# Sharing the base-score addition of the attention steps between GpSimd and VectorE, with the vector, GpSimd and row-load loops unrolled

A Trainium2 kernel in raw Bass, reviewed for correctness before it was run.

## The reference

~~~python
import numpy as np
import jax
import jax.numpy as jnp
def _softmax(x, axis=-1):
    return jax.nn.softmax(x, axis=axis)
def _gelu(x):
    return jax.nn.gelu(x, approximate=True)
def _silu(x):
    return jax.nn.silu(x)
def _sigmoid(x):
    return jax.nn.sigmoid(x)
def _layernorm(x, axis=-1, eps=1e-05):
    m = jnp.mean(x, axis=axis, keepdims=True)
    v = jnp.var(x, axis=axis, keepdims=True)
    return (x - m) / jnp.sqrt(v + eps)
def _scatter_add(tgt, idx, src, axis=0):
    return tgt.at[idx].add(src)
def _segment_sum(src, seg, n):
    return jax.ops.segment_sum(src, seg, n)
kernel_name = 'mk_gnn_ffn_d1_gnn_r8_beac92'
def setup_inputs(seed: int=0):
    np.random.seed(seed)
    _w = jnp.asarray
    def _rec_inputs():
        import jax
        import jax.numpy as jnp
        _gk = jax.random.key(seed)
        x = -0.0001126 + 1 * jax.random.normal(jax.random.fold_in(_gk, 1), (1250, 768), jnp.float32)
        _s = jax.random.randint(jax.random.fold_in(_gk, 2), (20000,), 0, 1250, jnp.int32)
        _d = jax.random.randint(jax.random.fold_in(_gk, 3), (20000,), 0, 1250, jnp.int32)
        _loop = jnp.arange(1250, dtype=jnp.int32)
        src = jnp.concatenate([_s, _d, _loop])
        dst = jnp.concatenate([_d, _s, _loop])
        _o = jnp.argsort(dst, stable=True)
        src = src[_o]
        dst = dst[_o]
        return (x, src, dst)
    x, src, dst = _rec_inputs()
    def _L0_gnn_setup():
        import jax, jax.numpy as jnp
        import numpy as np
        N_NODES = 1250
        NEG_SLOPE = 0.2
        EPS = 1e-16
        def gat_layer(x, W, att_src, att_dst, bias, src, dst, heads, out_ch, concat):
            n = x.shape[0]
            h = (x @ W.T).reshape(n, heads, out_ch)
            a_src = jnp.einsum('nhc,hc->nh', h, att_src)
            a_dst = jnp.einsum('nhc,hc->nh', h, att_dst)
            e = a_src[src] + a_dst[dst]
            e = jax.nn.leaky_relu(e, NEG_SLOPE)
            m = jax.ops.segment_max(e, dst, num_segments=n)
            ex = jnp.exp(e - m[dst])
            denom = jax.ops.segment_sum(ex, dst, num_segments=n)
            alpha = ex / (denom[dst] + EPS)
            msg = alpha[:, :, None] * h[src]
            out = jax.ops.segment_sum(msg, dst, num_segments=n)
            if concat:
                out = out.reshape(n, heads * out_ch)
            else:
                out = out.mean(axis=1)
            return out + bias
        key = jax.random.key(seed)
        ks = jax.random.split(key, 12)
        x = jax.random.normal(ks[0], (N_NODES, 768), dtype=jnp.float32)
        edge_index = jax.random.randint(ks[1], (2, 20000), 0, N_NODES, dtype=jnp.int64)
        s1 = 1.0 / np.sqrt(768.0)
        W1 = jax.random.normal(ks[2], (8 * 128, 768), dtype=jnp.float32) * s1
        att_src1 = jax.random.normal(ks[3], (8, 128), dtype=jnp.float32) * (1.0 / np.sqrt(128.0))
        att_dst1 = jax.random.normal(ks[4], (8, 128), dtype=jnp.float32) * (1.0 / np.sqrt(128.0))
        b1 = jnp.zeros((8 * 128,), dtype=jnp.float32)
        s2 = 1.0 / np.sqrt(1024.0)
        W2 = jax.random.normal(ks[5], (1 * 768, 1024), dtype=jnp.float32) * s2
        att_src2 = jax.random.normal(ks[6], (1, 768), dtype=jnp.float32) * (1.0 / np.sqrt(768.0))
        att_dst2 = jax.random.normal(ks[7], (1, 768), dtype=jnp.float32) * (1.0 / np.sqrt(768.0))
        b2 = jnp.zeros((768,), dtype=jnp.float32)
        return {'x': x, 'edge_index': edge_index, 'W1': W1, 'att_src1': att_src1, 'att_dst1': att_dst1, 'b1': b1, 'W2': W2, 'att_src2': att_src2, 'att_dst2': att_dst2, 'b2': b2}
    _L0_gnn_all = _L0_gnn_setup()
    _L0_gnn_in = {k: v for k, v in _L0_gnn_all.items() if k in ('W1', 'att_src1', 'att_dst1', 'b1', 'W2', 'att_src2', 'att_dst2', 'b2')}
    del _L0_gnn_all
    def _L0_ffn_setup():
        import jax, jax.numpy as jnp
        import numpy as np
        key = jax.random.key(seed)
        ks = jax.random.split(key, 6)
        B, N, D, E, S, H = (4, 512, 768, 4, 1024, 384)
        sc = lambda d: 1.0 / np.sqrt(d)
        return {'x': jax.random.normal(ks[0], (B, N, D), dtype=jnp.float32), 'phi': jax.random.normal(ks[1], (E, S, D), dtype=jnp.float32) * sc(D), 'w1': jax.random.normal(ks[2], (E, D, H), dtype=jnp.float32) * sc(D), 'b1': jnp.zeros((E, H), dtype=jnp.float32), 'w2': jax.random.normal(ks[3], (E, H, D), dtype=jnp.float32) * sc(H), 'b2': jnp.zeros((E, D), dtype=jnp.float32)}
    _L0_ffn_all = _L0_ffn_setup()
    _L0_ffn_in = {k: v for k, v in _L0_ffn_all.items() if k in ('phi', 'w1', 'b1', 'w2', 'b2')}
    del _L0_ffn_all
    return {'x': x, 'src': src, 'dst': dst, 'L0_gnn_W1': _L0_gnn_in['W1'], 'L0_gnn_att_src1': _L0_gnn_in['att_src1'], 'L0_gnn_att_dst1': _L0_gnn_in['att_dst1'], 'L0_gnn_b1': _L0_gnn_in['b1'], 'L0_gnn_W2': _L0_gnn_in['W2'], 'L0_gnn_att_src2': _L0_gnn_in['att_src2'], 'L0_gnn_att_dst2': _L0_gnn_in['att_dst2'], 'L0_gnn_b2': _L0_gnn_in['b2'], 'L0_ffn_phi': _L0_ffn_in['phi'], 'L0_ffn_w1': _L0_ffn_in['w1'], 'L0_ffn_b1': _L0_ffn_in['b1'], 'L0_ffn_w2': _L0_ffn_in['w2'], 'L0_ffn_b2': _L0_ffn_in['b2']}
def reference(x, src, dst, L0_gnn_W1, L0_gnn_att_src1, L0_gnn_att_dst1, L0_gnn_b1, L0_gnn_W2, L0_gnn_att_src2, L0_gnn_att_dst2, L0_gnn_b2, L0_ffn_phi, L0_ffn_w1, L0_ffn_b1, L0_ffn_w2, L0_ffn_b2):
    import jax
    import jax.numpy as jnp
    def _L0_gnn_ref(x, edge_index, W1, att_src1, att_dst1, b1, W2, att_src2, att_dst2, b2):
        import jax, jax.numpy as jnp
        import numpy as np
        N_NODES = 1250
        NEG_SLOPE = 0.2
        EPS = 1e-16
        def gat_layer(x, W, att_src, att_dst, bias, src, dst, heads, out_ch, concat):
            n = x.shape[0]
            h = (x @ W.T).reshape(n, heads, out_ch)
            a_src = jnp.einsum('nhc,hc->nh', h, att_src)
            a_dst = jnp.einsum('nhc,hc->nh', h, att_dst)
            e = a_src[src] + a_dst[dst]
            e = jax.nn.leaky_relu(e, NEG_SLOPE)
            m = jax.ops.segment_max(e, dst, num_segments=n)
            ex = jnp.exp(e - m[dst])
            denom = jax.ops.segment_sum(ex, dst, num_segments=n)
            alpha = ex / (denom[dst] + EPS)
            msg = alpha[:, :, None] * h[src]
            out = jax.ops.segment_sum(msg, dst, num_segments=n)
            if concat:
                out = out.reshape(n, heads * out_ch)
            else:
                out = out.mean(axis=1)
            return out + bias
        src, dst = (edge_index[0], edge_index[1])
        h = gat_layer(x, W1, att_src1, att_dst1, b1, src, dst, heads=8, out_ch=128, concat=True)
        h = jax.nn.relu(h)
        out = gat_layer(h, W2, att_src2, att_dst2, b2, src, dst, heads=1, out_ch=768, concat=True)
        return out
    def _L0_ffn_ref(x, phi, w1, b1, w2, b2):
        import jax, jax.numpy as jnp
        import numpy as np
        logits = jnp.einsum('bnd,esd->bnes', x, phi)
        B, N, E, S = logits.shape
        dispatch = jax.nn.softmax(logits, axis=1)
        combine = jax.nn.softmax(logits.reshape(B, N, E * S), axis=-1).reshape(B, N, E, S)
        slots = jnp.einsum('bnd,bnes->besd', x, dispatch)
        h = jax.nn.gelu(jnp.einsum('besd,edh->besh', slots, w1) + b1[None, :, None, :])
        y = jnp.einsum('besh,ehd->besd', h, w2) + b2[None, :, None, :]
        out = jnp.einsum('besd,bnes->bnd', y, combine)
        return out
    edge_index = jnp.stack([src, dst])
    x = x + _L0_gnn_ref(_layernorm(x, axis=-1), edge_index, L0_gnn_W1, L0_gnn_att_src1, L0_gnn_att_dst1, L0_gnn_b1, L0_gnn_W2, L0_gnn_att_src2, L0_gnn_att_dst2, L0_gnn_b2)
    x = x + _L0_ffn_ref(_layernorm(x, axis=-1)[None], L0_ffn_phi, L0_ffn_w1, L0_ffn_b1, L0_ffn_w2, L0_ffn_b2)[0]
    return x
_drawn_inputs = setup_inputs
def setup_inputs(seed=0):
    import zlib
    import numpy as np
    out = dict(_drawn_inputs(seed))
    spreads = {'L0_gnn_b1': (0.0, 0.1),
     'L0_gnn_b2': (0.0, 0.1),
     'L0_ffn_b1': (0.0, 0.1),
     'L0_ffn_b2': (0.0, 0.1)}
    factors = {'L0_gnn_att_dst1': 8.0, 'L0_gnn_att_src2': 8.0, 'L0_gnn_att_dst2': 8.0}
    for name, (base, spread) in spreads.items():
        noise = np.random.default_rng([zlib.crc32(name.encode()), seed]).standard_normal(out[name].shape)
        drawn = base * np.exp(spread * noise) if base else spread * noise
        out[name] = jnp.asarray(drawn.astype(out[name].dtype))
    for name, factor in factors.items():
        out[name] = (out[name] * factor).astype(out[name].dtype)
    return out
~~~

## The kernel before

This version passed the check below.

Parts that the change does not touch are left out, as marked.

~~~python
import math
import numpy as np
import concourse.bass as bass
from concourse import mybir
F32 = mybir.dt.float32
F16 = mybir.dt.float16
I32 = mybir.dt.int32
ALU = mybir.AluOpType
ACT = mybir.ActivationFunctionType
AX_X = mybir.AxisListType.X
ds = bass.ds
P = 128
N = 1250
NT = -(-N // P)
NP = NT * P
E = 41250
BLOCK = 3
EB = -(-E // (P * BLOCK))
ET = EB * BLOCK
D = 768
KD = D // P
HEADS = 8
C1 = HEADS * P
KC = C1 // P
EXPERTS = 4
SLOTS = 1024
HID = 384
KH = HID // P
ST = EXPERTS * SLOTS // P
STE = SLOTS // P
HALF = N // 2
BANK = 512
CHUNKS = ((0, 512), (512, 512), (1024, N - 1024))
CHUNKS_PADDED = ((0, 512), (512, 512), (1024, NP - 1024))
NO_NODE = 4095
MASK = 1e30
TINY = 1e-16
S_NORM = 256.0
S_WEIGHT = 1024.0
S_ACT = 32.0
S_PROB = 4096.0
S_COMB = 1.0
# ... lines 43 to 70 left out
def build(nc, x, edges, w1t, att1, gb1, w2t, att2, gb2, phi, fw1, fb1, fw2, fb2, out):
    mem = Memory(nc)
    taken = []
    def sem(name):
        taken.append(nc.alloc_semaphore(name=name))
# ... lines 76 to 82 left out
    scratch = {
        "a1": nc.dram_tensor("a1_rows", [HEADS * NT, P], F32).ap(),
        "a2": nc.dram_tensor("a2_rows", [NT, P], F32).ap(),
        "row_max": nc.dram_tensor("row_max_rows", [NT, P], F32).ap(),
        "logits": nc.dram_tensor("logits_t", [ST, P, N], F32).ap(),
        "x1": nc.dram_tensor("x1", [NP, D], F32).ap(),
# ... lines 89 to 109 left out
    mem.at = temps
    attend(nc, mem, sem, const, "gat1", HEADS, P, ln_c, h, nad1, scratch["a1"], gb1, turned=h1t)
    mem.at = after_h1t
    z = [mem(f"z_{q}", [P, NT, D], F16) for q in ("hi", "lo")]
# ... lines 114 to 116 left out
    mem.at = temps
    attend(nc, mem, sem, const, "gat2", 1, D, ln_c, z, nad2, scratch["a2"], gb2,
           residual=x, stored=scratch["x1"])
    new_part()
    mem.at = base
    x2t = [mem(f"x2t_{q}", [P, KD, NP], F16) for q in ("hi", "lo")]
    xw_at = mem.at
# ... lines 124 to 137 left out
    dispatch(nc, mem, sem, const, x2t, xw, phi, fb1, running_max, hid, scratch["logits"])
    mem.at = base
    comb = [mem(f"comb_{q}", [P, EXPERTS * KH, NP], F16) for q in ("hi", "lo")]
    end_comb = mem.at
# ... lines 142 to 157 left out
def constants(nc, mem, sem):
# ... lines 159 to 164 left out
    filled, made = sem("const_filled"), sem("const_made")
    with nc.Block() as block:
        @block.gpsimd
        def _(eng):
# ... lines 169 to 172 left out
            eng.memset(zeros[:, :], 0.0).then_inc(made, 1)
            eng.iota(iota[:, :], [[1, NP]], base=0, channel_multiplier=0,
                     allow_small_or_imprecise_dtypes=True).then_inc(made, 1)
            eng.wait_ge(filled, 2)
            eng.affine_select(out=ident[:, :], in_=ident[:, :], compare_op=ALU.not_equal, fill=1.0,
                              base=0, pattern=[[-1, P]], channel_multiplier=1).then_inc(made, 1)
            eng.affine_select(out=picks[:, :, :], in_=picks[:, :, :], compare_op=ALU.not_equal,
                              fill=1.0, base=0, pattern=[[1, EXPERTS], [-1, EXPERTS]],
                              channel_multiplier=0).then_inc(made, 1)
            eng.wait_ge(made, 6)
    return {"ident": ident, "picks": picks, "one": one, "eps": eps, "iota": iota, "zeros": zeros}
def norm_and_turn(nc, mem, sem, const, name, rows, turned, weights, stored_weights, in_weights):
    xs = mem("xs", [P, NT, D], F32)
# ... lines 186 to 196 left out
    with nc.psum_tensor(f"{name}_ps", [P, 2, 2 * BANK], F32) as ps, nc.Block() as block:
# ... lines 198 to 253 left out
def node_products(nc, mem, sem, const, xt, wf, in_wt, att1, h, nad, a_rows):
# ... lines 255 to 266 left out
    with (
        nc.psum_tensor("np_h", [P, 2, 2 * BANK], F32) as hp,
        nc.psum_tensor("np_t", [P, BANK], F32) as tp,
        nc.Block() as block,
    ):
# ... lines 272 to 278 left out
        def _(eng):
            def tile(t, u):
                at_least(eng, h_lo, t - 1)
                at_least(eng, weighted_ready, t - 1)
                for k in range(KD):
                    if isinstance(t, int) and t == 0:
                        eng.wait_ge(wt_lo, k + 1)
                    for c in range(2):
# ... lines 287 to 292 left out
            tile(1, 1)
            with eng.Fori(1, NT // 2) as pair:
                for u in range(2):
                    tile(2 * pair + u, u)
            eng.wait_ge(a_read, 1)
            eng.transpose(tp[0:HEADS * NT, 0:P], a_src[:, :, :].rearrange("p h t -> p (h t)"),
                          const["ident"][:, :]).then_inc(at_done, 1)
        @block.scalar
        def _(eng):
            for k in range(KD):
                eng.wait_ge(in_wt[k], 16)
                eng.activation(wt[0][:, k, :], wf[:, k, :], ACT.Copy, scale=S_WEIGHT).then_inc(wt_hi, 1)
            with eng.Fori(0, NT // 2) as pair:
                for u in range(2):
                    t = 2 * pair + u
                    eng.wait_ge(h_done, t + 1)
                    eng.activation(h[0][:, ds(t, 1), :], hp[:, u, :], ACT.Copy, scale=to_act)\
# ... lines 310 to 313 left out
        def _(eng):
# ... lines 315 to 319 left out
            for t in range(NT):
# ... lines 321 to 329 left out
                eng.tensor_reduce(a_all[:, t, :], weighted[:, :, :].rearrange("p s (h c) -> p (s h) c", c=P),
                                  AX_X, ALU.add).then_inc(a_done, 1)
            eng.wait_ge(a_done, NT)
            un = 1.0 / (S_NORM * S_WEIGHT)
# ... lines 334 to 339 left out
def count_edges(nc, mem, sem, const, edges, ln_c):
    RING = 3
# ... lines 342 to 373 left out
    with (
        nc.psum_tensor("ce_c", [P, 2, 3 * BANK], F32) as cp,
        nc.psum_tensor("ce_t", [P, BANK], F32) as tp,
        nc.Block() as block,
    ):
# ... lines 379 to 388 left out
        def edge_block(k, shift):
            return nc.s_assert_within(k + shift, 0, EB - 1, skip_runtime_bounds_check_because=(
                "the bounds are clamped to the blocks of edges"))
        @block.gpsimd
        def _(eng):
            eng.iota(up[:, :], [[1, EB], [0, BLOCK]], base=1, channel_multiplier=0,
                     allow_small_or_imprecise_dtypes=True).then_inc(iotas, 1)
            eng.iota(down[:, :], [[-1, EB], [0, BLOCK]], base=EB, channel_multiplier=0,
                     allow_small_or_imprecise_dtypes=True).then_inc(iotas, 1)
            eng.iota(tiles[:, :], [[1, NT]], base=0, channel_multiplier=0,
                     allow_small_or_imprecise_dtypes=True).then_inc(iotas, 1)
            eng.wait_ge(iotas, 3)
        @block.vector
        def _(eng):
# ... lines 403 to 427 left out
            eng.tensor_scalar(r[:, 0, :], tp[0:1, P + NT:P + 2 * NT], -1.0, float(EB),
                              ALU.mult, ALU.add).then_inc(rows, 1)
            eng.wait_ge(rows, 1)
            eng.tensor_scalar(r[:, 0, :], r[:, 0, :], float(EB - 1), None, ALU.min)\
               .then_inc(rows, 1)
            eng.wait_ge(rows, 2)
            eng.tensor_scalar(r[:, 1, :], r[:, 0, :], 1.0, None, ALU.add).then_inc(rows, 1)
            eng.wait_ge(rows, 3)
            eng.tensor_tensor(r[:, 1, :], r[:, 1, :], tp[0:1, P:P + NT], ALU.max).then_inc(rows, 1)
# ... lines 437 to 439 left out
            eng.wait_ge(rows, 6)
            eng.tensor_tensor_scan(r[:, 4, :], r[:, 3, :], r[:, 2, :], 0.0, ALU.mult, ALU.add)\
               .then_inc(rows, 1)
            eng.wait_ge(rows, 7)
# ... lines 444 to 449 left out
            def finish(j):
# ... lines 451 to 455 left out
                if j >= 1:
                    eng.wait_ge(out_ready, j)
                eng.tensor_scalar(penalty[:, :], c, 1.0, 1.0, ALU.min, ALU.subtract)\
                   .then_inc(pen_ready, 1)
                eng.wait_ge(pen_ready, j + 1)
                eng.wait_ge(ln_ready, j + 1)
                eng.scalar_tensor_tensor(ln_c[:, j, :], penalty[:, :], MASK, lns[:, :],
                                         ALU.mult, ALU.add).then_inc(out_ready, 1)
            for j, first, last, shift in spans(eng):
                with eng.Fori(first, last) as k:
                    eng.wait_ge(free, k + 1)
                    block_at = edge_block(k, shift) * BLOCK
                    slot = (k % RING) * BLOCK
                    for i in range(BLOCK):
                        eng.tensor_scalar(one_src[:, ds(slot + i, 1), :], const["iota"][:, :],
                                          src[:, ds(block_at + i, 1)], None, ALU.is_equal)\
                           .then_inc(src_ready, 1)
# ... lines 473 to 477 left out
        def _(eng):
# ... lines 479 to 484 left out
            for j, first, last, shift in spans(eng):
                with eng.Fori(first, last) as k:
                    eng.wait_ge(free, k + 1)
                    block_at = edge_block(k, shift) * BLOCK
                    slot = (k % RING) * BLOCK
                    for i in range(BLOCK):
                        eng.activation(apart[:, ds(k % 2, 1), i, :], const["iota"][:, j * P:(j + 1) * P],
                                       ACT.Abs, bias=minus_dst[:, ds(block_at + i, 1)])\
                           .then_inc(apart_ready, 1)
                    eng.wait_ge(apart_ready, k * BLOCK + BLOCK)
                    eng.activation(one_dst[:, ds(slot, BLOCK), :], apart[:, ds(k % 2, 1), :, :],
                                   ACT.Relu, bias=const["one"][:, 0:1], scale=-1.0).then_inc(dst_ready, 1)
                if j >= 1:
# ... lines 498 to 500 left out
        def _(eng):
            zeros = const["zeros"]
            eng.wait_ge(prep, 5)
            eng.transpose(tp[0:2 * NT, 0:P], ends[:, :], const["ident"][:, :]).then_inc(ends_turned, 1)
            eng.wait_ge(top_ready, 1)
            eng.transpose(tp[0:1, P:P + 2 * NT], top[:, :], const["ident"][0:2 * NT, 0:2 * NT])\
               .then_inc(top_turned, 1)
            eng.matmul(cp[:, 0, 0:P], zeros[:, 0:P], zeros[:, 0:P], start=True, stop=True)\
               .then_inc(free, RING)
            for j, first, last, shift in spans(eng):
                if j >= 2:
                    eng.wait_ge(out_ready, j - 1)
                for a, n in CHUNKS_PADDED:
                    eng.matmul(cp[:, j % 2, a:a + n], zeros[:, 0:P], zeros[:, 0:n],
                               start=True, stop=False, skip_group_check=True)
                with eng.Fori(first, last) as k:
                    eng.wait_ge(src_ready, k * BLOCK + BLOCK)
                    eng.wait_ge(dst_ready, k + 1)
                    slot = (k % RING) * BLOCK
                    for i in range(BLOCK):
                        for a, n in CHUNKS_PADDED:
                            mm = eng.matmul(cp[:, j % 2, a:a + n], one_dst[:, ds(slot + i, 1), :],
                                            one_src[:, ds(slot + i, 1), a:a + n],
                                            start=False, stop=False, skip_group_check=True)
                    mm.then_inc(free, 1)
                for a, n in CHUNKS_PADDED:
                    mm = eng.matmul(cp[:, j % 2, a:a + n], zeros[:, 0:P], zeros[:, 0:n],
                                    start=False, stop=True, skip_group_check=True)
                mm.then_inc(count_done, 1)
def attend(nc, mem, sem, const, name, heads, width, ln_c, h, nad, a_rows, bias, turned=None,
           residual=None, stored=None):
    steps = heads * NT
    s_row = mem("s_row", [P, 2, NP], F32)
    relus = mem("relus", [P, 2, NP], F32)
    base = mem("base", [P, 2, NP], F32)
    q = mem("q", [P, 2, NP], F32)
    pt = [mem(f"pt_{x}", [P, 2, NT, P], F16) for x in ("hi", "lo")]
    top = mem("top", [P, 2], F32)
    neg_top = mem("neg_top", [P, 2], F32)
    gate = mem("gate", [P, 2], F32)
    den = mem("den", [P, 4], F32)
    scaled = mem("scaled", [P, 2], F32)
    factor = mem("factor", [P, 2], F32)
    rows = mem("rows", [P, 2, width], F32)
    bias_all = mem("bias_all", [P, heads * width], F32)
    in_bias, bias_ready = sem(f"{name}_in_bias"), sem(f"{name}_bias")
    in_s = sem(f"{name}_in_s")
    relu_ready, base_ready, q_ready = sem(f"{name}_relu"), sem(f"{name}_base"), sem(f"{name}_q")
    neg_ready, p_ready = sem(f"{name}_neg"), sem(f"{name}_p")
    pt_turned, hi_ready, lo_ready = sem(f"{name}_ptt"), sem(f"{name}_hi"), sem(f"{name}_lo")
    out_done, scaled_ready, factor_ready = (
        sem(f"{name}_out"), sem(f"{name}_scaled"), sem(f"{name}_factor"))
    rows_ready, rows_turned = sem(f"{name}_rows"), sem(f"{name}_rows_t")
    th_ready, tl_ready = sem(f"{name}_th"), sem(f"{name}_tl")
    in_x, sum_ready, saved = [sem(f"{name}_in_x{i}") for i in range(2)], sem(f"{name}_sum"), [
        sem(f"{name}_saved{i}") for i in range(2)]
    xs = mem("res", [P, 2, width], F32) if residual is not None else None
    out_scale = S_ACT if turned else 1.0
    with (
        nc.psum_tensor(f"{name}_pt", [P, 2, 3 * BANK], F32) as tp,
        nc.psum_tensor(f"{name}_o", [P, 2, BANK], F32) as op,
        nc.Block() as block,
    ):
        def run(eng, step):
            rolled(eng, step, -1, 5, steps - 1, steps + 3)
        def valid(k):
            return not isinstance(k, int) or 0 <= k < steps
        def head_tile(k):
            return k // NT, k % NT
        @block.sync
        def _(eng):
            eng.dma_start(bias_all[:, :], bias.to_broadcast([P, heads * width])).then_inc(in_bias, 16)
            def load_s(head, slot):
                at_least(eng, in_s, 16 * head)
                at_least(eng, relu_ready, (head - 1) * NT)
                at_least(eng, base_ready, (head - 1) * NT)
                eng.dma_start(s_row[:, slot, :].rearrange("p (t n) -> p t n", t=NT),
                              a_rows[ds(head * NT, NT), :].unsqueeze(0).to_broadcast([P, NT, P]))\
                   .then_inc(in_s, 16)
            for head in range(min(heads, 2)):
                load_s(head, head)
            if heads > 2:
                with eng.Fori(1, heads // 2) as pair:
                    for slot in range(2):
                        load_s(2 * pair + slot, slot)
            if residual is not None:
                def load_x(k):
                    eng.dma_start(xs[:, k % 2, :], residual[k * P:(k + 1) * P, :])\
                       .then_inc(in_x[k % 2], 16)
                load_x(0)
                load_x(1)
                for k in range(steps):
                    eng.wait_ge(rows_ready, k + 1)
                    eng.dma_start(stored[k * P:(k + 1) * P, :], rows[:, k % 2, :])\
                       .then_inc(saved[k % 2], 16)
                    if k + 2 < steps:
                        load_x(k + 2)
                for u in range(2):
                    eng.wait_ge(saved[u], 16 * (steps // 2))
        @block.gpsimd
        def _(eng):
            def step(k, u):
                if valid(k + 1):
                    w = (u + 1) % 2
                    head, j = head_tile(k + 1)
                    eng.wait_ge(in_s, 16 * (head + 1))
                    at_least(eng, q_ready, k)
                    eng.tensor_tensor(base[:, w, :], s_row[:, ds(head % 2, 1), :],
                                      ln_c[:, ds(j, 1), :], ALU.add).then_inc(base_ready, 1)
            run(eng, step)
        @block.scalar
        def _(eng):
            eng.wait_ge(in_bias, 16)
            eng.activation(bias_all[:, :], bias_all[:, :], ACT.Copy, scale=out_scale)\
               .then_inc(bias_ready, 1)
            def step(k, u):
                w = (u + 1) % 2
                if valid(k + 1):
                    head, j = head_tile(k + 1)
                    eng.wait_ge(in_s, 16 * (head + 1))
                    at_least(eng, q_ready, k)
                    eng.activation(relus[:, w, :], s_row[:, ds(head % 2, 1), :], ACT.Relu,
                                   bias=nad[:, ds(k + 1, 1)], scale=-0.8).then_inc(relu_ready, 1)
                if valid(k):
                    eng.wait_ge(neg_ready, k + 1)
                    at_least(eng, factor_ready, k - 1)
                    eng.activation(q[:, u, :], q[:, u, :], ACT.Exp, bias=neg_top[:, u:u + 1],
                                   accum_out=den[:, u:u + 1]).then_inc(p_ready, 1)
                if turned and valid(k - 3):
                    head, j = head_tile(k - 3)
                    eng.wait_ge(rows_turned, k - 2)
                    eng.activation(turned[0][:, ds(head, 1), ds(j * P, P)],
                                   op[:, w, P:2 * P], ACT.Relu).then_inc(th_ready, 1)
                if valid(k - 1):
                    eng.wait_ge(pt_turned, k)
                    at_least(eng, out_done, k - 2)
                    eng.activation(pt[0][:, w, :, :].rearrange("p t n -> p (t n)"),
                                   tp[:, w, 0:NP], ACT.Copy, scale=S_PROB).then_inc(hi_ready, 1)
            run(eng, step)
        @block.vector
        def _(eng):
            eng.wait_ge(bias_ready, 1)
            def step(k, u):
                w = (u + 1) % 2
                if valid(k + 1):
                    eng.wait_ge(relu_ready, k + 2)
                    eng.wait_ge(base_ready, k + 2)
                    at_least(eng, pt_turned, k)
                    eng.memset(gate[:, w:w + 1], 0.0)
                    eng.tensor_tensor_reduce(q[:, w, :], relus[:, w, :], base[:, w, :], 1.0, -MASK / 2,
                                             ALU.add, ALU.max, top[:, w:w + 1]).then_inc(q_ready, 1)
                    eng.wait_ge(q_ready, k + 2)
                    at_least(eng, p_ready, k)
                    eng.tensor_scalar(neg_top[:, w:w + 1], top[:, w:w + 1], -1.0, None, ALU.mult)\
                       .then_inc(neg_ready, 1)
                if turned and valid(k - 3):
                    head, j = head_tile(k - 3)
                    eng.wait_ge(th_ready, k - 2)
                    eng.scalar_tensor_tensor(turned[1][:, ds(head, 1), ds(j * P, P)],
                                             op[:, w, P:2 * P], 0.0,
                                             turned[0][:, ds(head, 1), ds(j * P, P)],
                                             ALU.max, ALU.subtract).then_inc(tl_ready, 1)
                if valid(k - 1):
                    eng.wait_ge(hi_ready, k)
                    eng.scalar_tensor_tensor(pt[1][:, w, :, :].rearrange("p t n -> p (t n)"),
                                             tp[:, w, 0:NP], S_PROB,
                                             pt[0][:, w, :, :].rearrange("p t n -> p (t n)"),
                                             ALU.mult, ALU.subtract).then_inc(lo_ready, 1)
                if valid(k - 2):
                    rows_out(k - 2, u)
                if valid(k):
                    eng.wait_ge(p_ready, k + 1)
                    eng.tensor_scalar(scaled[:, u:u + 1], den[:, u:u + 1], S_PROB * S_ACT / out_scale,
                                      TINY, ALU.mult, ALU.add).then_inc(scaled_ready, 1)
                    eng.wait_ge(scaled_ready, k + 1)
                    at_least(eng, rows_ready, k - 1)
                    eng.reciprocal(factor[:, u:u + 1], scaled[:, u:u + 1]).then_inc(factor_ready, 1)
            def rows_out(k, u):
                eng.wait_ge(out_done, k + 1)
                eng.wait_ge(factor_ready, k + 1)
                head, _ = head_tile(k)
                if turned:
                    at_least(eng, rows_turned, k - 1)
                    eng.scalar_tensor_tensor(rows[:, u, :], op[:, u, 0:P], factor[:, u:u + 1],
                                             bias_all[:, ds(head * P, P)], ALU.mult, ALU.add)\
                       .then_inc(rows_ready, 1)
                else:
                    if isinstance(k, int):
                        eng.wait_ge(in_x[u], 16 * (k // 2 + 1))
                    else:
                        eng.wait_ge(in_x[u], 16 * ((k - u) // 2 + 1))
                    if not isinstance(k, int) or k >= 2:
                        eng.wait_ge(saved[u], 16 * ((k - u) // 2))
                    eng.tensor_tensor(rows[:, u, :], xs[:, u, :], bias_all[:, :], ALU.add)\
                       .then_inc(sum_ready, 1)
                    eng.wait_ge(sum_ready, k + 1)
                    half = D // 2
                    eng.scalar_tensor_tensor(rows[:, u, :].rearrange("p (c n) -> p c n", c=2),
                                             op[:, :, 0:half], factor[:, u:u + 1],
                                             rows[:, u, :].rearrange("p (c n) -> p c n", c=2),
                                             ALU.mult, ALU.add).then_inc(rows_ready, 1)
            run(eng, step)
        @block.tensor
        def _(eng):
            def step(k, u):
                w = (u + 1) % 2
                if valid(k):
                    eng.wait_ge(p_ready, k + 1)
                    at_least(eng, lo_ready, k - 1)
                    for t in range(NT):
                        mm = eng.transpose(tp[:, u, t * P:(t + 1) * P], q[:, u, t * P:(t + 1) * P],
                                           const["ident"][:, :])
                    mm.then_inc(pt_turned, 1)
                if turned and valid(k - 2):
                    eng.wait_ge(rows_ready, k - 1)
                    eng.transpose(op[:, u, P:2 * P], rows[:, u, :], const["ident"][:, :])\
                       .then_inc(rows_turned, 1)
                if valid(k - 1):
                    head, _ = head_tile(k - 1)
                    eng.wait_ge(lo_ready, k)
                    at_least(eng, tl_ready if turned else rows_ready, k - 2 if turned else k - 1)
                    for t in range(NT):
                        for g in range(2 if not turned else 1):
                            cols = min(width, D // 2)
                            place = op[:, g if not turned else w, 0:cols]
                            at = head * P if turned else g * cols
                            mm = split_product(eng, place, [x[:, w, t, :] for x in pt],
                                               [x[:, t, ds(at, cols)] for x in h],
                                               t == 0, t == NT - 1)
                    mm.then_inc(out_done, 1)
            run(eng, step)
def second_products(nc, mem, sem, const, h1t, w2t, att2, z, nad, a_rows):
    G = D // 2
    wf = mem("wf", [P, KC, D], F32)
    wt = [mem(f"wt_{q}", [P, KC, D], F16) for q in ("hi", "lo")]
    att = mem("att", [P, 2, D], F32)
    junk = mem("junk", [P, 2, G], F32)
    a = mem("a", [P, 2, NT], F32)
    a_turned = mem("a_turned", [NT, P], F32)
    PARTS = 4
# ... lines 741 to 745 left out
    with (
        nc.psum_tensor("sp_z", [P, 2, 2 * BANK], F32) as zp,
        nc.psum_tensor("sp_t", [P, BANK], F32) as tp,
        nc.Block() as block,
    ):
        def banks(u):
            return zp[:, u, :].rearrange("p (c n) -> p c n", c=2)[:, :, 0:G]
        def pairs(x, t):
            return x[:, ds(t, 1), :].rearrange("p a (c n) -> p (a c) n", c=2)
        @block.sync
        def _(eng):
# ... lines 757 to 765 left out
        def _(eng):
            def tile(t, u):
                at_least(eng, a_read, 2 * t - 2)
                for k in range(KC):
                    if isinstance(t, int) and t == 0:
                        eng.wait_ge(wt_lo, k + 1)
                    for c in range(2):
# ... lines 773 to 781 left out
        def _(eng):
            for k in range(KC):
                eng.wait_ge(in_wt[k * PARTS // KC], 16)
                eng.activation(wt[0][:, k, :], wf[:, k, :], ACT.Copy, scale=S_WEIGHT).then_inc(wt_hi, 1)
            with eng.Fori(0, NT // 2) as pair:
                for u in range(2):
                    t = 2 * pair + u
                    eng.wait_ge(z_done, t + 1)
                    eng.activation(pairs(z[0], t), banks(u), ACT.Copy, scale=1.0 / S_WEIGHT)\
# ... lines 791 to 794 left out
        def _(eng):
# ... lines 796 to 801 left out
            def tile(t, u):
# ... lines 803 to 805 left out
                for n in range(2):
                    at_least(eng, a_read, 2 * t + n)
                    eng.tensor_tensor_reduce(junk[:, :, :], banks(u),
                                             att[:, n, :].rearrange("p (c m) -> p c m", c=2),
                                             un, 0.0, ALU.mult, ALU.add,
                                             a[:, n, t:t + 1]).then_inc(a_read, 1)
            for t in range(NT):
# ... lines 813 to 817 left out
def expert_inputs(nc, mem, sem, x2t, wf, in_w, xw):
    W = EXPERTS * HID
# ... lines 820 to 823 left out
    with nc.psum_tensor("ei_ps", [P, 2, W], F32) as ps, nc.Block() as block:
        @block.tensor
        def _(eng):
            def tile(t, u):
                at_least(eng, lo_ready, t - 1)
                for k in range(KD):
                    if isinstance(t, int) and t == 0:
                        eng.wait_ge(wt_lo, k + 1)
                    for c in range(W // BANK):
# ... lines 833 to 839 left out
        def _(eng):
            for k in range(KD):
                eng.wait_ge(in_w[k], 16)
                eng.activation(wt[0][:, k, :], wf[:, k, :], ACT.Copy, scale=S_WEIGHT).then_inc(wt_hi, 1)
            with eng.Fori(0, NT // 2) as pair:
                for u in range(2):
                    t = 2 * pair + u
                    eng.wait_ge(done, t + 1)
                    eng.activation(xw[0][:, ds(t, 1), :], ps[:, u, :], ACT.Copy, scale=scale)\
                       .then_inc(hi_ready, 1)
        @block.vector
        def _(eng):
            for k in range(KD):
                eng.wait_ge(wt_hi, k + 1)
                eng.scalar_tensor_tensor(wt[1][:, k, :], wf[:, k, :], S_WEIGHT, wt[0][:, k, :],
                                         ALU.mult, ALU.subtract).then_inc(wt_lo, 1)
            with eng.Fori(0, NT // 2) as pair:
                for u in range(2):
                    t = 2 * pair + u
                    eng.wait_ge(hi_ready, t + 1)
                    eng.scalar_tensor_tensor(xw[1][:, ds(t, 1), :], ps[:, u, :], scale,
                                             xw[0][:, ds(t, 1), :], ALU.mult, ALU.subtract)\
                       .then_inc(lo_ready, 1)
def dispatch(nc, mem, sem, const, x2t, xw, phi, fb1, running_max, hid, logits):
# ... lines 864 to 884 left out
    with (
        nc.psum_tensor("di_l", [P, 3 * BANK], F32) as lp,
        nc.psum_tensor("di_t", [P, 3 * BANK], F32) as tp,
        nc.psum_tensor("di_h", [P, 2, BANK], F32) as hp,
        nc.Block() as block,
    ):
        def valid(s):
            return not isinstance(s, int) or 0 <= s < ST
        def run(eng, step):
            rolled(eng, step, -1, 3, ST - 1, ST + 2)
        @block.sync
        def _(eng):
            eng.dma_start(bias[:, :], fb1.to_broadcast([P, EXPERTS * HID])).then_inc(in_bias, 16)
            def step(s, u):
# ... lines 899 to 902 left out
                if valid(s):
                    eng.wait_ge(lg_ready, s + 1)
                    eng.dma_start(logits[ds(s, 1), :, :], lg[:, u, :]).then_inc(kept[u], 16)
            run(eng, step)
            for u in range(2):
                eng.wait_ge(kept[u], 16 * (ST // 2))
# ... lines 909 to 916 left out
        def _(eng):
            def step(s, u):
# ... lines 919 to 946 left out
                if valid(s):
# ... lines 948 to 950 left out
                    eng.activation(p[:, u, 0:N], lg[:, u, :], ACT.Exp, bias=neg[:, u:u + 1],
                                   accum_out=den[:, u:u + 1]).then_inc(p_ready, 1)
            run(eng, step)
        @block.vector
        def _(eng):
            eng.wait_ge(in_bias, 16)
            eng.wait_ge(max_set, 1)
            def step(s, u):
# ... lines 959 to 970 left out
                if valid(s - 2):
# ... lines 972 to 975 left out
                    eng.scalar_tensor_tensor(g[:, :], hp[:, u, 0:HID], inv[:, u:u + 1],
                                             bias[:, ds(expert * HID, HID)], ALU.mult, ALU.add)\
                       .then_inc(gel, 1)
                    eng.wait_ge(gel, 4 * k + 1)
                    eng.tensor_tensor(g1[:, :], g[:, :], g[:, :], ALU.mult).then_inc(gel, 1)
                    eng.wait_ge(gel, 4 * k + 2)
                    eng.tensor_scalar(g1[:, :], g1[:, :], 0.044715, 1.0, ALU.mult, ALU.add)\
                       .then_inc(gel, 1)
                    eng.wait_ge(gel, 4 * k + 3)
                    eng.tensor_tensor(g2[:, :], g1[:, :], g[:, :], ALU.mult).then_inc(gel, 1)
                if valid(s - 2):
                    k = s - 2
                    eng.wait_ge(th_ready, k + 1)
                    eng.scalar_tensor_tensor(g1[:, :], th[:, :], 1.0, g[:, :], ALU.add, ALU.mult)\
                       .then_inc(twice, 1)
                    eng.wait_ge(hid_hi, k + 1)
# ... lines 992 to 1005 left out
                if valid(s):
# ... lines 1007 to 1010 left out
                    eng.tensor_scalar(inv[:, u:u + 1], inv[:, u:u + 1], 1.0 / (S_PROB * S_ACT), None,
                                      ALU.mult).then_inc(inv_ready, 1)
            run(eng, step)
            eng.wait_ge(max_ready, ST)
            eng.wait_ge(hid_lo, ST)
        @block.tensor
        def _(eng):
            eng.wait_ge(zeroed, 2)
            def step(s, u):
                w = (u + 1) % 2
                def logits_of(channels):
                    for k in channels:
                        for a, n in CHUNKS:
                            mm = split_product(eng, lp[:, a:a + n], [q[:, u, k, :] for q in ph],
                                               [q[:, k, a:a + n] for q in x2t],
                                               k == 0, k == KD - 1)
                    return mm
                if valid(s):
                    eng.wait_ge(ph_lo, s + 1)
# ... lines 1030 to 1040 left out
                if valid(s - 1):
# ... lines 1042 to 1048 left out
                    mm.then_inc(h_done, 1)
            run(eng, step)
def combine(nc, mem, sem, const, running_max, hid, comb, slot_sums, lt, max_rows, logits):
    STEPS = STE // 2
    GROUPS = 2 * EXPERTS
    COLS = ((0, 320), (320, HALF - 320))
# ... lines 1055 to 1062 left out
    sums_dram = nc.dram_tensor("slot_sums", [EXPERTS, N], F32).ap()
# ... lines 1064 to 1072 left out
    BLOCKS = [(ht, c) for ht in range(KH) for c in range(2)]
    def groups(eng, steps, finish):
        def one(G, v, more):
            for i in range(1, STEPS):
                steps(G, v, i)
            if more:
                steps(G + 1, 1 - v, 0)
            finish(G, v)
        steps(0, 0, 0)
        one(0, 0, True)
        one(1, 1, True)
        with eng.Fori(1, GROUPS // 2 - 1) as pair:
            one(2 * pair, 0, True)
            one(2 * pair + 1, 1, True)
        one(GROUPS - 2, 0, True)
        one(GROUPS - 1, 1, False)
    with (
        nc.psum_tensor("co_c", [P, len(BLOCKS), BANK], F32) as cp,
        nc.psum_tensor("co_s", [P, 2, BANK], F32) as sp,
        nc.Block() as block,
    ):
        def turned_max(t):
            return cp[:, t // 4, (t % 4) * P:(t % 4 + 1) * P]
        @block.sync
        def _(eng):
# ... lines 1098 to 1115 left out
        def _(eng):
# ... lines 1117 to 1120 left out
            def step(G, v, i):
                k = STEPS * G + i
                if i == 0:
                    return
                if i == 1:
                    at_least(eng, rows_done, G - 1)
                eng.wait_ge(p_ready, k + 1)
                at_least(eng, sum_ready, (STEPS - 1) * G + i - 1)
                eng.tensor_tensor(sums[:, v, :, :], p[:, 0, :, :] if i == 1 else sums[:, v, :, :],
                                  p[:, i % 2, :, :], ALU.add).then_inc(sum_ready, 1)
            groups(eng, step, lambda G, v: None)
        @block.scalar
# ... lines 1133 to 1243 left out
def expert_outputs(nc, mem, sem, comb, slot_sums, wf, wt, fw2, fb2, x1, out):
    K = EXPERTS * KH
    G = D // 2
# ... lines 1247 to 1258 left out
    with (
        nc.psum_tensor("eo_y", [P, 2, 2 * BANK], F32) as yp,
        nc.psum_tensor("eo_r", [P, 2, BANK], F32) as rp,
        nc.Block() as block,
    ):
# ... lines 1264 to 1272 left out
        def _(eng):
# ... lines 1274 to 1276 left out
            for t in range(NT):
                u = t % 2
                if t >= 2:
                    eng.wait_ge(y_ready, t - 1)
                eng.dma_start(xs[:, u, :], x1[t * P:(t + 1) * P, :]).then_inc(in_x[u], 16)
                if t >= 1:
                    store(eng, t - 1)
# ... lines 1284 to 1298 left out
        def _(eng):
# ... lines 1300 to 1308 left out
            for t in range(NT):
# ... lines 1310 to 1315 left out
                eng.wait_ge(inv_ready, 2 * t + 2)
                eng.wait_ge(in_x[u], 16 * (t // 2 + 1))
                if t >= 2:
                    eng.wait_ge(kept[u], 16 * (t // 2))
                eng.scalar_tensor_tensor(pairs(y, u), banks(u), inv[:, u:u + 1], pairs(xs, u),
                                         ALU.mult, ALU.add).then_inc(y_ready, 1)
        @block.tensor
        def _(eng):
# ... lines 1324 to 1343 left out
def kernel(**inputs):
# ... lines 1345 to 1366 left out
    args = [nc.dram_tensor(k, v.shape, mybir.dt.from_np(v.dtype), kind="ExternalInput").ap()
            for k, v in arrays.items()]
    out = nc.dram_tensor("out_x", (N, D), F32, kind="ExternalOutput").ap()
# ... lines 1370 to 1373 left out
~~~

## The change

In `attend`, every step adds the broadcast source scores to the log-count tile to form `base`, and GpSimd did all of these additions. The change gives every fourth one to VectorE to relieve GpSimd, and replaces `base_ready` with one semaphore per producer, `base_pool` and `base_dve`. Two helper functions give the expected count of each producer. The vector, GpSimd and row-load programs become plain Python loops so that the counts are build-time integers, and the unused `gate` tile is dropped.

~~~diff
--- before.py
+++ after.py
@@ -536,17 +536,17 @@
     q = mem("q", [P, 2, NP], F32)
     pt = [mem(f"pt_{x}", [P, 2, NT, P], F16) for x in ("hi", "lo")]
     top = mem("top", [P, 2], F32)
     neg_top = mem("neg_top", [P, 2], F32)
-    gate = mem("gate", [P, 2], F32)
     den = mem("den", [P, 4], F32)
     scaled = mem("scaled", [P, 2], F32)
     factor = mem("factor", [P, 2], F32)
     rows = mem("rows", [P, 2, width], F32)
     bias_all = mem("bias_all", [P, heads * width], F32)
     in_bias, bias_ready = sem(f"{name}_in_bias"), sem(f"{name}_bias")
     in_s = sem(f"{name}_in_s")
-    relu_ready, base_ready, q_ready = sem(f"{name}_relu"), sem(f"{name}_base"), sem(f"{name}_q")
+    relu_ready, q_ready = sem(f"{name}_relu"), sem(f"{name}_q")
+    base_pool, base_dve = sem(f"{name}_base_pool"), sem(f"{name}_base_dve")
     neg_ready, p_ready = sem(f"{name}_neg"), sem(f"{name}_p")
     pt_turned, hi_ready, lo_ready = sem(f"{name}_ptt"), sem(f"{name}_hi"), sem(f"{name}_lo")
     out_done, scaled_ready, factor_ready = (
         sem(f"{name}_out"), sem(f"{name}_scaled"), sem(f"{name}_factor"))
@@ -566,24 +566,27 @@
         def valid(k):
             return not isinstance(k, int) or 0 <= k < steps
         def head_tile(k):
             return k // NT, k % NT
+        def dve_makes_base(k):
+            return k % 4 == 3
+        def bases_of_dve(k):
+            return (k + 1) // 4
+        def bases_of_pool(k):
+            return k - bases_of_dve(k)
         @block.sync
         def _(eng):
             eng.dma_start(bias_all[:, :], bias.to_broadcast([P, heads * width])).then_inc(in_bias, 16)
             def load_s(head, slot):
                 at_least(eng, in_s, 16 * head)
                 at_least(eng, relu_ready, (head - 1) * NT)
-                at_least(eng, base_ready, (head - 1) * NT)
+                at_least(eng, base_pool, bases_of_pool((head - 1) * NT))
+                at_least(eng, base_dve, bases_of_dve((head - 1) * NT))
                 eng.dma_start(s_row[:, slot, :].rearrange("p (t n) -> p t n", t=NT),
                               a_rows[ds(head * NT, NT), :].unsqueeze(0).to_broadcast([P, NT, P]))\
                    .then_inc(in_s, 16)
-            for head in range(min(heads, 2)):
-                load_s(head, head)
-            if heads > 2:
-                with eng.Fori(1, heads // 2) as pair:
-                    for slot in range(2):
-                        load_s(2 * pair + slot, slot)
+            for head in range(heads):
+                load_s(head, head % 2)
             if residual is not None:
                 def load_x(k):
                     eng.dma_start(xs[:, k % 2, :], residual[k * P:(k + 1) * P, :])\
                        .then_inc(in_x[k % 2], 16)
@@ -598,17 +601,15 @@
                 for u in range(2):
                     eng.wait_ge(saved[u], 16 * (steps // 2))
         @block.gpsimd
         def _(eng):
-            def step(k, u):
-                if valid(k + 1):
-                    w = (u + 1) % 2
-                    head, j = head_tile(k + 1)
+            for k in range(steps):
+                if not dve_makes_base(k):
+                    head, j = head_tile(k)
                     eng.wait_ge(in_s, 16 * (head + 1))
-                    at_least(eng, q_ready, k)
-                    eng.tensor_tensor(base[:, w, :], s_row[:, ds(head % 2, 1), :],
-                                      ln_c[:, ds(j, 1), :], ALU.add).then_inc(base_ready, 1)
-            run(eng, step)
+                    at_least(eng, q_ready, k - 1)
+                    eng.tensor_tensor(base[:, k % 2, :], s_row[:, head % 2, :], ln_c[:, j, :], ALU.add)\
+                       .then_inc(base_pool, 1)
         @block.scalar
         def _(eng):
             eng.wait_ge(in_bias, 16)
             eng.activation(bias_all[:, :], bias_all[:, :], ACT.Copy, scale=out_scale)\
@@ -642,12 +643,18 @@
             eng.wait_ge(bias_ready, 1)
             def step(k, u):
                 w = (u + 1) % 2
                 if valid(k + 1):
+                    if dve_makes_base(k + 1):
+                        head, j = head_tile(k + 1)
+                        eng.wait_ge(in_s, 16 * (head + 1))
+                        at_least(eng, q_ready, k)
+                        eng.tensor_tensor(base[:, w, :], s_row[:, head % 2, :], ln_c[:, j, :], ALU.add)\
+                           .then_inc(base_dve, 1)
                     eng.wait_ge(relu_ready, k + 2)
-                    eng.wait_ge(base_ready, k + 2)
+                    at_least(eng, base_pool, bases_of_pool(k + 2))
+                    at_least(eng, base_dve, bases_of_dve(k + 2))
                     at_least(eng, pt_turned, k)
-                    eng.memset(gate[:, w:w + 1], 0.0)
                     eng.tensor_tensor_reduce(q[:, w, :], relus[:, w, :], base[:, w, :], 1.0, -MASK / 2,
                                              ALU.add, ALU.max, top[:, w:w + 1]).then_inc(q_ready, 1)
                     eng.wait_ge(q_ready, k + 2)
                     at_least(eng, p_ready, k)
@@ -684,23 +691,21 @@
                     eng.scalar_tensor_tensor(rows[:, u, :], op[:, u, 0:P], factor[:, u:u + 1],
                                              bias_all[:, ds(head * P, P)], ALU.mult, ALU.add)\
                        .then_inc(rows_ready, 1)
                 else:
-                    if isinstance(k, int):
-                        eng.wait_ge(in_x[u], 16 * (k // 2 + 1))
-                    else:
-                        eng.wait_ge(in_x[u], 16 * ((k - u) // 2 + 1))
-                    if not isinstance(k, int) or k >= 2:
-                        eng.wait_ge(saved[u], 16 * ((k - u) // 2))
+                    eng.wait_ge(in_x[u], 16 * (k // 2 + 1))
+                    if k >= 2:
+                        eng.wait_ge(saved[u], 16 * (k // 2))
                     eng.tensor_tensor(rows[:, u, :], xs[:, u, :], bias_all[:, :], ALU.add)\
                        .then_inc(sum_ready, 1)
                     eng.wait_ge(sum_ready, k + 1)
                     half = D // 2
                     eng.scalar_tensor_tensor(rows[:, u, :].rearrange("p (c n) -> p c n", c=2),
                                              op[:, :, 0:half], factor[:, u:u + 1],
                                              rows[:, u, :].rearrange("p (c n) -> p c n", c=2),
                                              ALU.mult, ALU.add).then_inc(rows_ready, 1)
-            run(eng, step)
+            for k in range(-1, steps + 3):
+                step(k, k % 2)
         @block.tensor
         def _(eng):
             def step(k, u):
                 w = (u + 1) % 2
~~~

## The check

The check is the build for the chip, then a run in the instruction-level simulator with its race detector on. The run must end, and the outputs must be finite and agree with the reference within bounds. The ways it can end:

A. it passes
B. a data race: two accesses to the same memory (SBUF, PSUM or DRAM) that nothing orders, a PSUM bank conflict among them
C. a semaphore race: a wait that different increments can meet, or an increment or clear that is not ordered with a wait and can change what the wait sees
D. deadlock or hang: instructions wait on each other for ever, whether the build finds the cycle, the simulator stops, or the run times out
E. NaN or inf turns up in an output or on the way
F. wrong values: finite, but they differ from the reference by more than the check allows
G. a read of memory that was never written or still holds another tile's data, or an access out of bounds
H. the build refuses the kernel: no space, an operand or instruction that the hardware rules do not allow, or a check of the builder such as low-precision accumulation
I. the chip stops the program with an error

## The review, before the run

**Geometry.** NT = 10, so `steps` is 80 for gat1 and 10 for gat2. VectorE runs `step(k, k % 2)` for k from -1 to steps + 2. Python gives -1 % 2 = 1, so `w` equals (k+1) % 2 as before. The last turned tile needs k = steps + 2, which the range reaches.

**`base` slots.** For index i the slot is i % 2 on both producers. GpSimd waits for `q_ready` of i - 1 and VectorE waits for `q_ready` of k, with i = k + 1. Either wait means the reduce of index i - 2 has finished with the slot. Safe.

**`s_row`.** `load_s` waits at multiples of ten.
- `bases_of_dve(10)` = 11 // 4 = 2 (indices 3 and 7), and `bases_of_pool(10)` = 8. Both are right.
- At 20, 30 and 40 the DVE counts are 5, 7 and 10, also right.
- Negative arguments for head 0 are presumably skipped by `at_least`, as elsewhere.

**`gate`.** Nothing read it, and its memset carried no increment. `top` is still protected: the wait on `p_ready` at the end of the previous step implies that the older `neg_top` read is done. `q` is still protected by `at_least(eng, pt_turned, k)`.

**`rows`, `saved`, `in_x`.** In `rows_out`, k and u have the same parity, so k // 2 equals (k - u) // 2. Unchanged.

**Semaphore supply.** Each call to `attend` takes one semaphore more. The visible names stay well below the 256 that the Trainium skill's overview page states.

**Consumer counts on VectorE.** This place deserves the least trust. Before the reduce for index k + 1, the code waits `at_least(eng, base_pool, bases_of_pool(k + 2))` and `at_least(eng, base_dve, bases_of_dve(k + 2))`. The argument k + 2 is an exclusive bound, because indices 0 to k + 1 must be ready.

With `return k % 4 == 3`, the number of DVE indices below n is n // 4. The helper instead returns `(k + 1) // 4`, which also counts index n itself. The two differ exactly when n % 4 == 3, and the multiples of ten in `load_s` never hit that case.

Trace for gat1:
- k = -1: n = 1, DVE wait 0, pool wait 1. Passes.
- k = 0: n = 2, DVE wait 0, pool wait 2. Passes. Reduce, `neg_top`, `scaled` and `factor` run.
- k = 1: n = 3. `relu_ready` reaches 3. The pool wait is 3 - 1 = 2 and passes, although three pool bases are needed. The DVE wait is (3 + 1) // 4 = 1.

`base_dve` is incremented only by VectorE's own addition, under `if dve_makes_base(k + 1)`. That is first true for index 3, at k = 2. VectorE is in order and sits at k = 1, so it waits for an instruction that comes later in its own stream.

The other engines then run dry:
- GpSimd stops at index 4, which needs `q_ready` 3; only 2 was reached.
- ScalarE finishes the relu of index 3, then waits for `neg_ready` 3.
- TensorE waits for `p_ready` 3.
- Sync waits for `relu_ready` 10 before head 2.

Nothing can raise `base_dve`, so the block never ends.

The same error makes the pool wait one short, which would let the reduce read `base[:, 0, :]` before GpSimd's addition for index 2 is known to be done. The DVE wait stands in front of that reduce, so the hang comes first. Counts of `n // 4` and `n - n // 4` would cure both.

**Numerics and shapes.** The addition has the same operands and dtype on either engine, and integer indices replace `ds(..., 1)` with matching [P, NP] shapes. No concern.

Chances: A 2%, B 2%, C 1%, D 93%, E 0%, F 1%, G 0%, H 1%, I 0%.

Forecast: D

## The result

The version deadlocked.

~~~text
DeadlockException: Deadlock detected!
simulate(): machine quiescent with 41 timeline(s) still parked — deadlock:
  core 0 I-4184: parked on SemWait { wait: SyncWait { sync_type: semaphore, id: 160, ant_name: Some("gat1_relu"), wait_mode: sem_ge_imm, wait_value: Some(10), wait_reg: None }, receive_overhead_ns: 0 }
  core 0 I-4222: parked on SemWait { wait: SyncWait { sync_type: semaphore, id: 161, ant_name: Some("gat1_q"), wait_mode: sem_ge_imm, wait_value: Some(3), wait_reg: None }, receive_overhead_ns: 35 }
  core 0 I-4224: parked on DeviceAcquire { device: Engine { engine: Pool, component: WAIT_STAGE }, role: OTHER, parts: DeviceParts { mask: 65535, mode: 0 } }
  core 0 I-4412: parked on SemWait { wait: SyncWait { sync_type: semaphore, id: 164, ant_name: Some("gat1_neg"), wait_mode: sem_ge_imm, wait_value: Some(3), wait_reg: None }, receive_overhead_ns: 4 }
  core 0 I-4582: parked on SemWait { wait: SyncWait { sync_type: semaphore, id: 163, ant_name: Some("gat1_base_dve"), wait_mode: sem_ge_imm, wait_value: Some(1), wait_reg: None }, receive_overhead_ns: 11 }
  core 0 I-6320: parked on DeviceAcquire { device: Engine { engine: PE, component: WAIT_STAGE }, role: OTHER, parts: DeviceParts { mask: 65535, mode: 0 } }
  core 0 I-6320: parked on SemWait { wait: SyncWait { sync_type: semaphore, id: 168, ant_name: Some("gat1_lo"), wait_mode: sem_ge_imm, wait_value: Some(1), wait_reg: None }, receive_overhead_ns: 29 }
  core 0 I-6321: parked on DeviceAcquire { device: Engine { engine: PE, component: WAIT_STAGE }, role: OTHER, parts: DeviceParts { mask: 65535, mode: 0 } }
  core 0 I-6322: parked on DeviceAcquire { device: Engine { engine: PE, component: WAIT_STAGE }, role: OTHER, parts: DeviceParts { mask: 65535, mode: 0 } }
  core 0 I-6323: parked on DeviceAcquire { device: Engine { engine: PE, component: WAIT_STAGE }, role: OTHER, parts: DeviceParts { mask: 65535, mode: 0 } }
  core 0 I-6324: parked on DeviceAcquire { device: Engine { engine: PE, component: WAIT_STAGE }, role: OTHER, parts: DeviceParts { mask: 65535, mode: 0 } }
  core 0 I-6325: parked on DeviceAcquire { device: Engine { engine: PE, component: WAIT_STAGE }, role: OTHER, parts: DeviceParts { mask: 65535, mode: 0 } }
  core 0 I-6326: parked on DeviceAcquire { device: Engine { engine: PE, component: WAIT_STAGE }, role: OTHER, parts: DeviceParts { mask: 65535, mode: 0 } }
  core 0 I-6327: parked on DeviceAcquire { device: Engine { engine: PE, component: WAIT_STAGE }, role: OTHER, parts: DeviceParts { mask: 65535, mode: 0 } }
  core
~~~

## The repair

A later version passed the same check. Against the failing version:

~~~diff
--- before.py
+++ after.py
@@ -564,19 +564,19 @@
         def run(eng, step):
             rolled(eng, step, -1, 5, steps - 1, steps + 3)
         def valid(k):
             return not isinstance(k, int) or 0 <= k < steps
         def head_tile(k):
             return k // NT, k % NT
         def dve_makes_base(k):
             return k % 4 == 3
         def bases_of_dve(k):
-            return (k + 1) // 4
+            return k // 4
         def bases_of_pool(k):
             return k - bases_of_dve(k)
         @block.sync
         def _(eng):
             eng.dma_start(bias_all[:, :], bias.to_broadcast([P, heads * width])).then_inc(in_bias, 16)
             def load_s(head, slot):
                 at_least(eng, in_s, 16 * head)
                 at_least(eng, relu_ready, (head - 1) * NT)
                 at_least(eng, base_pool, bases_of_pool((head - 1) * NT))
~~~

## Why

**The fault.** One helper counts VectorE's share of the bases one too high at some arguments:

- `return k % 4 == 3` gives VectorE the indices 3, 7, 11 and so on.
- `return (k + 1) // 4` is meant to say how many of these have been made.
- The callers pass an exclusive bound. Before the reduce of index k + 1, VectorE runs `at_least(eng, base_dve, bases_of_dve(k + 2))`, because indices 0 to k + 1 must be ready.

Below n there are n // 4 such indices. The helper's value also counts index n, so it is one too high exactly when n % 4 == 3. The first such n is 3, reached at VectorE's k = 1, and there the wait is for (3 + 1) // 4 = 1.

**Code order.** The waiter is VectorE's wait in `step(1, 1)`, before the reduce of index 2. The only increment of `base_dve` is VectorE's own `tensor_tensor` under `if dve_makes_base(k + 1)`. It first applies in `step(2, 0)`, for index 3. The holder therefore comes later in the same in-order stream as the waiter, and VectorE waits for itself. This is the message's park on `gat1_base_dve` for 1.

**The other parks follow from that one.**
- GpSimd makes bases 0, 1 and 2 and skips 3. At index 4 it needs `gat1_q` to reach 3, which comes from the reduce of index 2, behind VectorE's wait.
- ScalarE at k = 2 has issued the relu of index 3 and needs `gat1_neg` 3. That comes from the `neg_top` operation after the same reduce.
- TensorE at k = 1 has passed its wait for `p_ready` 2 and needs `gat1_lo` 1. That comes from the `pt[1]` operation later in VectorE's step 1.
- Sync, loading head 2, needs `gat1_relu` 10. ScalarE has issued only four relus.

**The repair.** The single line `return k // 4` removes the fault. At n = 3 the DVE wait becomes 0. At n = 4 it becomes 1, and VectorE's own addition for index 3 stands before it in the same step. This is a cure, because the number now equals what has been issued.

The same line also corrects `bases_of_pool`, which is `k - bases_of_dve(k)`. At n = 3 the failing version asked for 2 pool bases although 3 are needed. That wait would have let the reduce of index 2 start before GpSimd's third addition was known to be done. The deadlock hides this: no run above shows such a race, and a version with only the DVE wait corrected was not run.

**What is not involved.** The arguments in `load_s` are multiples of ten, where both formulas agree (2 at 10, 5 at 20, 7 at 30). The unrolled loops, the removed `gate` and the simplified `saved` and `in_x` waits are kept unchanged in the later version that passed.

**What is not settled.** The message is cut off, so only some of the 41 parked timelines can be read. The body of `at_least` is left out above; the trace assumes that it skips waits of zero or less.

## On a chip

It would hang a chip too, since VectorE waits on a semaphore that only a later instruction of its own in-order queue raises. The Trainium skill's page on debugging hangs names unsatisfiable semaphore waits as a cause of kernel hangs, which end in an execution timeout. This rests on that page and on the code; no chip run is shown.

## The review in hindsight

The forecast and the cause were right. The deciding step was to treat the argument as an exclusive bound and put n = 3 into the helper: "The DVE wait is (3 + 1) // 4 = 1", followed by the search for the only increment of `base_dve`, one step later on the same engine.

The review also noticed that the pool wait was one short, and that the DVE wait in front of the reduce makes the hang come first.

One statement was wrong: "TensorE waits for `p_ready` 3." The tool shows TensorE on `gat1_lo` for 1. At k = 1 its `step` first passes `eng.wait_ge(p_ready, k + 1)` with 2, and then meets `eng.wait_ge(lo_ready, k)` under `valid(k - 1)`. The increment for that wait lies in VectorE's step 1 after the blocked reduce, so TensorE never gets to k = 2. Reading TensorE's step to its end would have shown this. The slip does not touch the cause. The parks named for GpSimd, ScalarE and Sync match the message.

## What to carry to other kernels

When one semaphore is split into one per producer, tabulate the count function against the ownership rule for every residue, and decide first whether the argument is an inclusive index or an exclusive bound. Checks at round arguments can miss the error: here multiples of ten agreed and n = 3 did not. When an engine waits on a semaphore that only it raises, find the increments that the wait counts in its own stream and make sure they come before the wait. If one count is a total minus another count, an excess in that other count is a shortfall in the first, and a hang may hide the race.
